# A change to a kernel

A Trainium2 kernel in raw Bass. Each change is traced through the code before it is run; then its result is given, and at the end why.

## The inputs

From the reference program:

~~~python
kernel_name = 'mk_adj_ffn_d2_adj_r2_99be3e'
~~~

The reference program's inputs, by name, type and shape:

~~~text
x: float32 [32, 256, 128]
adj: float32 [256, 256]
L0_gnn_bias_in: float32 [256, 128]
L0_gnn_bias_out: float32 [256, 128]
L0_gnn_gate_w_in: float32 [128, 1]
L0_gnn_gate_b_in: float32 [256, 1]
L0_gnn_gate_w_out: float32 [128, 1]
L0_gnn_gate_b_out: float32 [256, 1]
L0_gnn_loop_gate: float32 [128, 1]
L0_ffn_W1: float32 [128, 512]
L0_ffn_b1: float32 [512]
L0_ffn_Wg: float32 [512, 8]
L0_ffn_bg: float32 [8]
L0_ffn_Wd: float32 [8, 512, 128]
L0_ffn_bd: float32 [8, 128]
L1_gnn_Wg0: float32 [128, 128]
L1_gnn_bg0: float32 [128]
L1_gnn_Wg1: float32 [128, 128]
L1_gnn_bg1: float32 [128]
L1_gnn_Wih: float32 [4, 512, 128]
L1_gnn_Whh: float32 [4, 512, 128]
L1_gnn_bih: float32 [4, 512]
L1_gnn_bhh: float32 [4, 512]
L1_ffn_router_w: float32 [8, 128]
L1_ffn_w1: float32 [8, 341, 128]
L1_ffn_w2: float32 [8, 128, 341]
L1_ffn_w3: float32 [8, 341, 128]
~~~

## The kernel

This version passes the check below. Parts that the changes do not touch are left out, as marked.

~~~python
from contextlib import ExitStack, contextmanager
import concourse.bass as bass
from concourse import mybir
P = 128
F32 = mybir.dt.float32
I32 = mybir.dt.int32
U32 = mybir.dt.uint32
ALU = mybir.AluOpType
ACT = mybir.ActivationFunctionType
AX_X = mybir.AxisListType.X
PE_ENGINE = mybir.EngineType.PE
DVE_ENGINE = mybir.EngineType.DVE
SP_ENGINE = mybir.EngineType.SP
LN_EPS = 1e-5
RSQRT_MAGIC = 0x5F3759DF
TOPK_EPS = 1e-9
BANK = 512
QUAD = 32
# ... lines 19 to 25 left out
        self.tr, self.xt, self.h, self.act, self.lg = tr, xt, h, act, lg
# ... lines 27 to 35 left out
def build(nc, x, adj_t, bias_io, gate_w, gate_b, w1, b1, wg, bg, wd, bd, g0_w, g0_b, g1_w, g1_b, wih_t, whh_t, bih, bhh,
          router_t, up_t, down_t, out):
    TOK, D = x.shape
    NTILE = TOK // P
    N = adj_t.shape[0]
    MC = N // P
    E = router_t.shape[1]
    HID = w1.shape[1]
    KH = HID // P
# ... lines 45 to 48 left out
    GATES = 4
    assert D == P and E == 8 and MC == 2 and MAX_SKIP == 4 and HC * KU == UP
    HALVES = 2
    NH = NTILE // HALVES
    NSLOT0 = NTILE + E
    PARTS = ((0, 3 * NH // 4), (3 * NH // 4, 3 * NH // 2), (3 * NH // 2, NTILE))
# ... lines 55 to 58 left out
    BATCHES = ((0, NH), (NH, NH + NH // 2), (NH + NH // 2, NTILE))
# ... lines 60 to 63 left out
    with ExitStack() as ctx:
        def sb(name, shape, dt=F32):
            return ctx.enter_context(nc.sbuf_tensor("sb_" + name, shape, dt))
        def sem(name):
            return ctx.enter_context(nc.semaphore(name))
        DR = D + 4
# ... lines 70 to 74 left out
        X = sb("X", [P, NTILE, D])
        R1 = sb("R1", [P, NH * DR + NH * D])
        R2 = sb("R2", [P, NTILE * D])
        R3 = sb("R3", [P, 6 * BANK])
        XN = R1[:, 0:NTILE * D].rearrange("p (t d) -> p t d", d=D)
        XR = R1[:, 0:NH * DR].rearrange("p (t d) -> p t d", d=DR)
        xn = [sb(f"xn{u}", [P, 8, D]) for u in range(2)]
        XS = sb("XS", [P, 2 * 8 * DR])
        xt = [sb(f"xt{u}", [P, 8 * P]) for u in range(2)]
        ident = sb("ident", [P, P])
        before = sb("before", [P, P])
# ... lines 86 to 111 left out
        wih_sb = sb("wih_sb", [P, MAX_SKIP, GATES * P])
        whh_sb = sb("whh_sb", [P, MAX_SKIP, GATES * P])
        bih_sb = sb("bih_sb", [P, MAX_SKIP * GATES])
        bhh_sb = sb("bhh_sb", [P, MAX_SKIP * GATES])
        lb_sb = sb("lb_sb", [P, MAX_SKIP * GATES])
        rt_sb = sb("rt_sb", [P, E])
        ST = sb("ST", [P, NTILE, 6])
        MEAN = sb("MEAN", [P, NTILE])
        RSTD = sb("RSTD", [P, NTILE])
        ln_t = sb("ln_t", [P, 4, NTILE])
        ln_i = sb("ln_i", [P, NTILE], I32)
        ln_p = sb("ln_p", [P, 4, NTILE // 2])
        minus_half = sb("minus_half", [P, NTILE // 2])
        LG = sb("LG", [P, NTILE, E])
        NMR = sb("NMR", [P, NTILE])
        GT = sb("GT", [P, NTILE])
        dest_i = sb("dest_i", [P, 2, NTILE], I32)
        tile_e = sb("tile_e", [P, max(NSLOT0, NS)], I32)
        slot_k = sb("slot_k", [P, NS])
        slot_gate = sb("slot_gate", [P, NS])
        slot_row = sb("slot_row", [P, NS], I32)
        pause_p = sb("pause_p", [P, 1])
        bank = [ctx.enter_context(nc.psum_tensor(f"bank{i}", [P, BANK], F32)) for i in range(8)]
        def view(region, at, *shape):
            n = 1
            for s in shape:
                n *= s
            names = "abcd"[:len(shape)]
            v = region[:, at:at + n]
            if len(shape) == 1:
                return v
            return v.rearrange(f"p ({' '.join(names)}) -> p {' '.join(names)}", **dict(zip(names, shape)))
# ... lines 144 to 204 left out
        rb, rd = route_sems("b1", True), route_sems("d1", False)
# ... lines 206 to 212 left out
        class RouteSpace:
            def __init__(self, region, at, region2=None, at2=0, nt=NH):
# ... lines 215 to 217 left out
                self.oh = [view(region, at + k * n, E, nt) for k in range(2)]
                self.mask, self.tot = (view(region, at + k * n, E, nt) for k in (2, 3))
                self.cum, self.rank, self.w1, self.w2 = (view(region2, at2 + k * n, E, nt) for k in range(4))
                self.tables = region[:, at:at + 4 * n]
                self.exps = self.oh[1]
        space = {(0, b): RouteSpace(R2, 2 * KH * BANK, nt=hi - lo) for b, (lo, hi) in enumerate(PARTS)}
        space |= {
                 (1, 0): RouteSpace(XS, 0), (1, 1): RouteSpace(R2, 7 * 8 * D, nt=NH // 2),
                 (1, 2): RouteSpace(R3, 4 * KU * P, nt=NH // 2)}
# ... lines 227 to 233 stand in the diff
        te1 = te[:, 0:NS]
        assert NS <= HALVES * NSLOT0
        def by_token(v):
            return v.rearrange("p e t -> p (e t)").rearrange("p (t e) -> p t e", e=E)
# ... lines 238 to 242 left out
        b2_tr, b2_xt, b2_h, b2_act, b2_y, b2_yo = (sem("b2_" + n) for n in "tr xt h act y yo".split())
# ... lines 244 to 255 left out
        F = [view(R2, 0, N, NH // MC), view(R1, NH * DR, N, NH // MC)]
        WK = NH * P
        axt = [view(R2, WK + u * BANK, BANK) for u in range(2)]
        hb = [view(R2, WK + (2 + u) * BANK, BANK) for u in range(2)]
        h1 = [view(R2, WK + (4 + u) * BANK, BANK) for u in range(2)]
        zs = [view(R2, WK + (6 + u) * BANK, 4, P) for u in range(2)]
        l_x, l_g, l_act, l_ig, l_fc, l_c, l_tc, l_h = (sem("l_" + n) for n in "x g act ig fc c tc h".split())
        gb = [[view(R2, WK + (u * GATES + k) * BANK, BANK) for k in range(GATES)] for u in range(2)]
        cst = [view(R3, u * BANK, BANK) for u in range(2)]
        tcs = [view(R3, (2 + u) * BANK, BANK) for u in range(2)]
        hst = [view(R3, (4 + u) * BANK, BANK) for u in range(2)]
# ... lines 267 to 284 stand in the diff
        d2_up_in = [sem(f"d2_up_in{j}") for j in range(8)]
        d2_meta, d2_meta_step = sem("d2_meta"), sem("d2_meta_step")
        RING = 7
        d2_out = [sem(f"d2_out{i}") for i in range(RING)]
        sl = [view(R3, u * KU * P, KU * P) for u in range(2)]
        hm = [view(R3, (2 + u) * KU * P, KU * P) for u in range(2)]
# ... lines 291 to 293 left out
        xe = [view(XS, u * 8 * DR, 8, DR) for u in range(2)]
        yd = [view(R2, i * 8 * D, 8, D) for i in range(RING)]
# ... lines 296 to 302 left out
        GH = NH // MC
        Fb = [f.rearrange("p n b -> p b n") for f in F]
        lstm_steps = []
# ... lines 306 to 312 left out
        NL = len(lstm_steps)
        assert all(cw * GH <= BANK for p, t, s, w0, cw in lstm_steps)
        SCATTER_STEP = 13
        def nodes_of(half, p, t, w0, cw):
            first = w0 * p + t
            return F[half][:, first:first + (cw - 1) * p + 1:p, :]
        def gates_of(t):
            return (0, 2, 1, 3) if t > 0 else (0, 2, 3)
        gates_before, sums_before = [0], [0]
        for step in lstm_steps:
            gates_before.append(gates_before[-1] + len(gates_of(step[1])))
            sums_before.append(sums_before[-1] + (step[1] > 0))
        def inputs_done(n):
            p, t, s, w0, cw = lstm_steps[n]
# ... lines 327 to 367 left out
        def _(sp):
# ... lines 369 to 414 left out
            def d2_load(g):
                u = g % 2
                if g >= 2:
                    sp.wait_ge(d2_tr, 2 * (g - 1))
                    sp.wait_ge(d2_meta, g - 1)
                sp.dma_start(xe[u], rows_of(expert_in, GROUPS[g], 8)).then_inc(d2_in[u], 16)
            def d2_weights(g, first=0, end=8):
# ... lines 422 to 425 left out
                for j in range(first, end):
                    if g > 0:
                        sp.wait_ge(d2_h, 8 * g - 7 + j)
                    elif j == 4:
                        sp.wait_ge(l_g, HALVES * gates_before[NL])
# ... lines 431 to 452 left out
            sp.wait_ge(rd.tiles, 1)
# ... lines 454 to 458 left out
            for g in range(1, ND2):
                if g + 1 < ND2 and g + 1 not in READY:
                    d2_load(g + 1)
                if g == READY[0]:
                    sp.wait_ge(rd.tiles, 2)
                elif g == READY[1]:
                    sp.wait_ge(rd.tiles, 3)
# ... lines 466 to 485 left out
        def _(pool):
            def step(ins):
                ins.then_inc(pool_step, 1)
                n_pool[0] += 1
                pool.wait_ge(pool_step, n_pool[0])
# ... lines 491 to 498 left out
            step(pool.memset(ones[:, :], 1.0))
            step(pool.affine_select(out=before[:, :], in_=ones[:, :], compare_op=ALU.is_gt, fill=0.0, base=0,
# ... lines 501 to 503 left out
            pool.iota(pair_row[:, :], [[2, NTILE]], base=PADS, channel_multiplier=2 * NTILE, allow_small_or_imprecise_dtypes=True)
            pool.iota(open_row_b[:, :], [[P, E]], base=OPEN0 * P, channel_multiplier=0, allow_small_or_imprecise_dtypes=True)
            pool.iota(open_row[:, :], [[P, E]], base=CLOSED1 * P, channel_multiplier=0, allow_small_or_imprecise_dtypes=True)
            pool.iota(pad_row[:, :], [[P, NS]], base=0, channel_multiplier=1, allow_small_or_imprecise_dtypes=True)
            pool.iota(iota_s[:, :], [[1, CLOSED1]], base=0, channel_multiplier=0,
                      allow_small_or_imprecise_dtypes=True).then_inc(const_ready, 1)
            def ln_finish(lo, hi, negated, done):
                me, ve, mo, vo = (ST[:, lo:hi, i] for i in (1, 2, 4, 5))
                s, d, v, t = (ln_p[:, i, 0:hi - lo] for i in range(4))
                pool.tensor_tensor(s, me, mo, ALU.add)
                pool.tensor_tensor(d, me, mo, ALU.subtract)
                step(pool.tensor_tensor(v, ve, vo, ALU.add))
                pool.tensor_scalar(MEAN[:, lo:hi], s, 0.5, None, ALU.mult)
                pool.tensor_scalar(v, v, 1.0 / D, LN_EPS, ALU.mult, ALU.add)
                step(pool.tensor_scalar(d, d, 0.5, None, ALU.mult))
                step(pool.tensor_tensor(d, d, d, ALU.mult))
                step(pool.tensor_tensor(v, v, d, ALU.add))
                ins = pool.tensor_tensor(RSTD[:, lo:hi], v, minus_half[:, 0:hi - lo], ALU.pow)
                if negated:
                    step(ins)
                    step(pool.tensor_tensor(t, MEAN[:, lo:hi], RSTD[:, lo:hi], ALU.mult))
                    ins = pool.tensor_scalar(NMR[:, lo:hi], t, -1.0, None, ALU.mult)
                ins.then_inc(done, 1)
            for g in range(1, NA):
                if (batch_of(g, LN_BATCHES), g) in ((1, 1), (2, 2), (3, 5)):
                    first, end = LN_BATCHES[batch_of(g, LN_BATCHES)]
                    pool.wait_ge(a_st, end)
# ... lines 531 to 534 left out
                for t in range(8 * g, 8 * g + 8):
                    ins = pool.tensor_scalar(XN[:, t, :], X[:, t, :], MEAN[:, t:t + 1], RSTD[:, t:t + 1],
# ... lines 537 to 543 left out
            def scatter_b(b):
# ... lines 545 to 547 left out
                lo, hi = PARTS[b]
# ... lines 549 to 562 left out
            def scatter_d():
                pool.wait_ge(rd.dest, 1)
                for t in range(NH):
                    pool.wait_ge(l_h, NL + SCATTER_STEP + (NL - 1 - SCATTER_STEP) * t // NH)
# ... lines 567 to 571 left out
            def gather(lo, hi, done):
# ... lines 573 to 577 left out
                for t in range(lo, hi):
                    i = t - NH
                    if t < NH:
                        pool.wait_ge(b2_h, min(KH * (done + 1) + 5 * (t - lo) // 8, KH * NB2))
                    elif i < 3 * NGH:
                        pool.wait_ge(c1_h, i // 3 + 1)
                    else:
                        pool.wait_ge(l_h, i - 3 * NGH + 1)
# ... lines 586 to 602 left out
            def rows_in(b):
                pool.wait_ge(rd.dest, b + 1)
                lo, hi = BATCHES[b]
                for i in range(2 * (hi - lo)):
                    t, k = lo + i // 2, i % 2
                    pool.wait_ge(d2_h, IN_AT[b - 1] + 5 * i // 8)
# ... lines 609 to 622 left out
            for i in range(HOME_MORE, 8 * ND2):
                pool.wait_ge(d2_h, min(HOME_REST + 5 * (i - HOME_MORE) // 8, 8 * ND2))
                rows_home(i)
        @block.scalar
        def _(act):
            def copy_xt(r, g, u):
                act.wait_ge(r.tr, g + 1)
                act.activation(xt[u][:, 0:BANK], bank[u][:, :], ACT.Copy).then_inc(r.xt, 1)
# ... lines 631 to 636 left out
            def z_copy(g):
                if g >= 2:
                    act.wait_ge(z_z, g - 1)
                for h in range(2):
                    act.wait_ge(z_tr, 2 * g + h + 1)
                    act.activation(zt[g % 2][:, h * BANK:(h + 1) * BANK], bank[h][:, :], ACT.Copy).then_inc(z_xt, 1)
            def z_part_copy(i):
# ... lines 644 to 647 left out
                rows = 2 * QUAD * (end - first)
                act.activation(zp[0:rows, :], bank[6][0:rows, :], ACT.Copy).then_inc(z_pc, 1)
            def z_tanh(i):
                first, end = GATE_BATCHES[i]
                act.wait_ge(z_zb, 2 * i + 2)
                act.activation(th[:, 8 * first:8 * end, :], zb[:, 8 * first:8 * end, :], ACT.Tanh, scale=0.5).then_inc(z_th, 1)
# ... lines 654 to 688 left out
            def b1_copy(b):
                act.wait_ge(rb.tr, b + 1)
                act.activation(xt[b // 2 % 2][:, b % 2 * BANK:(b % 2 + 1) * BANK], bank[b % 2][:, :], ACT.Copy).then_inc(rb.xt, 1)
# ... lines 692 to 696 left out
            def b1_part_copy(b):
# ... lines 698 to 700 left out
                act.activation(part_sb[b % 2], bank[6][:, :], ACT.Copy).then_inc(b1_part_sb, 1)
            def route_copies(layer, r, b, source):
                w = space[layer, b]
                n = flat(w.rank).shape[1]
                act.wait_ge(r.ranks, b + 1)
                act.activation(flat(w.rank), source[:, 0:n], ACT.Copy)
                act.activation(flat(w.tot), source[:, n:2 * n], ACT.Copy).then_inc(r.ranks_sb, 1)
            def route_exp(layer, r, half):
                w = space[layer, half]
                act.wait_ge(r.flat, 2 * half + 1)
                act.activation(w.exps, w.exps, ACT.Exp).then_inc(r.flat, 1)
# ... lines 712 to 757 left out
            def r_copy(half, g, source):
                n = half * NGH + g
                act.wait_ge(rd.tr, n + 1)
                if g >= 2:
                    act.wait_ge(rd.lg, n - 1)
                act.activation(r_cols[half][g % 2], source[:, :], ACT.Copy).then_inc(rd.xt, 1)
            def g_mixed(half, i):
# ... lines 765 to 768 left out
                act.activation(axt[i % 2], bank[0][:, :], ACT.Copy).then_inc(c1_axc, 1)
# ... lines 770 to 779 left out
            def g_act(half):
                for i in range(NGH + 3):
# ... lines 782 to 784 left out
                        g_out(half, i - 3)
                    if 1 <= i <= NGH:
                        g_relu(half, i - 1)
# ... lines 788 to 793 stand in the diff
                g_act(half)
                for n, (p, t, s, w0, cw) in enumerate(lstm_steps):
                    c = cw * GH
                    steps0, gates0 = half * NL, half * gates_before[NL]
                    if n >= 2:
                        act.wait_ge(l_h, steps0 + n - 1)
                    for i, k in enumerate(gates_of(t)):
# ... lines 801 to 818 stand in the diff
                act.activation(yd[i // 8][:, i % 8, :], bank[6 + i % 2][:, 0:D], ACT.Copy,
                               scale=slot_gate[:, i:i + 1]).then_inc(d2_yo, 1)
            def r_norm(g):
# ... lines 822 to 824 left out
                for t in range(4 * g, 4 * g + 4):
                    q = NH + t
                    ins = act.activation(XR[:, t, 0:D], X[:, q, :], ACT.Identity, scale=RSTD[:, q:q + 1],
                                         bias=NMR[:, q:q + 1])
                ins.then_inc(rd.xn, 1)
            def r_store(i):
                g = LG_AT[i]
                act.wait_ge(d2_y, i - 1)
                act.activation(LG[:, NH + 4 * g:NH + 4 * g + 4, :],
                               bank[6 + i % 2][:, P:P + 4 * E].rearrange("p (j e) -> p j e", e=E), ACT.Copy).then_inc(rd.st, 1)
            def d2_act(i):
                g, j = i // 8, i % 8
                if i in R_AT:
                    r_copy(1, R_AT[i], bank[1])
                act.wait_ge(d2_h, i + 1)
                if i >= 2:
                    act.wait_ge(d2_m, i - 1)
                act.activation(sl[j % 2][0:HC, :], bank[2 + 2 * (j % 2)][0:HC, 0:KU * P], ACT.Silu).then_inc(d2_silu, 1)
                if j == 2 and g > 0:
                    d2_rows(g, 1)
                if j == 6 and g + 1 < ND2:
                    d2_rows(g + 1, 0)
                if i in LG_AT:
                    r_store(i)
                if 2 <= i < ROWS_ON_ACT + 2:
                    rows_out(i - 2)
                if i in XN_ACT_AT:
                    r_norm(XN_ACT_AT[i])
                for b, at in ROUTE_AT.items():
                    if i == at + 2:
# ... lines 855 to 862 stand in the diff
        def _(pe):
            def load_experts(first, n):
                _, r = nc.values_load_multi_w_load_instructions(
# ... lines 866 to 873 left out
            def z_transposes(g):
                for h in range(2):
# ... lines 876 to 881 left out
                    if g >= 4:
                        pe.wait_ge(rb.xt, 2 * ((g - 4) // 2) + h + 1)
                    for j in range(4):
                        tr = pe.transpose(bank[h][:, j * P:(j + 1) * P], XN[:, 8 * g + 4 * h + j, :], ident[:, :])
                    tr.then_inc(z_tr, 1)
# ... lines 887 to 897 left out
            def z_gates(i):
                first, end = GATE_BATCHES[i]
                rows = 2 * QUAD * (end - first)
# ... lines 901 to 903 left out
                for j in range(4):
                    tr = pe.transpose(bank[7][:, j * P:j * P + rows], zp[0:rows, j * P:(j + 1) * P], ident[0:rows, 0:rows])
                tr.then_inc(z_lg, 1)
# ... lines 907 to 935 left out
            def transposes4(g, u, r, rows, ready):
                pe.wait_ge(*ready)
                if not known_below(g, 2):
                    pe.wait_ge(r.xt, g - 1)
                for j in range(4):
                    tr = pe.transpose(bank[u][:, j * P:(j + 1) * P], rows[u][:, j, :], ident[:, :])
                tr.then_inc(r.tr, 1)
            def hidden(r, g, u):
                pe.wait_ge(r.xt, g + 1)
# ... lines 945 to 949 left out
            def rank(layer, r, b, target):
                m = flat(space[layer, b].mask)
                n = m.shape[1]
                pe.wait_ge(r.mask, b + 1)
                pe.matmul(target[:, 0:n], before[:, :], m, start=True, stop=True)
                pe.matmul(target[:, n:2 * n], ones[:, :], m, start=True, stop=True).then_inc(r.ranks, 1)
            def b1_transposes(b):
                pe.wait_ge(rb.xn, b // 2 + 1)
                pe.wait_ge(z_xt, min(8 + 4 * (b // 2), 2 * NA) - 1 + b % 2)
                if b >= 2:
                    pe.wait_ge(rb.xt, b - 1)
                for j in range(4):
                    tr = pe.transpose(bank[b % 2][:, j * P:(j + 1) * P], XN[:, 4 * b + j, :], ident[:, :])
                tr.then_inc(rb.tr, 1)
            def b1_up(b, c):
                n = KH * b + c
                if c == 0:
                    pe.wait_ge(rb.xt, b + 1)
# ... lines 968 to 981 left out
            def b1_logits(b):
# ... lines 983 to 987 left out
                for j in range(4):
                    tr = pe.transpose(bank[7][:, j * P:(j + 1) * P], part_sb[b % 2][:, j * P:(j + 1) * P], ident[:, :])
                tr.then_inc(rb.lg, 1)
# ... lines 991 to 1041 left out
            pe.wait_ge(rb.xt, NG)
# ... lines 1043 to 1069 left out
            def t_transposes(half, g, target):
                if g == 0:
                    pe.wait_ge(l_h, (half + 1) * NL)
                for j in range(4):
                    tr = pe.transpose(target[:, j * P:(j + 1) * P],
                                      Fb[half][:, MC * g + j // MC, j % MC * P:(j % MC + 1) * P], ident[:, :])
                tr.then_inc(t_tr, 1)
            def r_transposes(half, g, target):
                if half == 0:
                    pe.wait_ge(rd.xn, g + 1)
                elif g in XN_DVE_AT.values():
                    pe.wait_ge(rd_xn_dve, list(XN_DVE_AT.values()).index(g) + 1)
                else:
                    pe.wait_ge(rd.xn, NGH + list(XN_ACT_AT.values()).index(g) + 1)
                for j in range(4):
                    tr = pe.transpose(target[:, j * P:(j + 1) * P], XR[:, 4 * g + j, 0:D], ident[:, :])
                tr.then_inc(rd.tr, 1)
            def r_logits(half, g, target, at):
                pe.wait_ge(rd.xt, half * NGH + g + 1)
# ... lines 1089 to 1091 left out
                mm.then_inc(rd.lg, 1)
# ... lines 1093 to 1127 left out
            for half in range(HALVES):
                if half > 0:
                    pe.wait_ge(l_act, gates_before[NL - 1])
                for i in range(NGH + 3):
# ... lines 1132 to 1142 left out
                    if half > 0 and i == 1:
                        pe.wait_ge(l_act, gates_before[NL])
                        t_transposes(0, 0, bank[4])
                        t_transposes(0, 1, bank[5])
                    if half > 0 and i >= 3 and i % 2 == 1:
                        if i >= 5:
                            pe.wait_ge(rd.xt, i - 3)
                        r_transposes(0, i - 3, bank[5])
                        r_transposes(0, i - 2, bank[6])
                    if half > 0 and i >= 4 and i % 2 == 0:
                        if i >= 6:
                            pe.wait_ge(rd.st, i - 4)
# ... lines 1155 to 1160 left out
                for n, (p, t, s, w0, cw) in enumerate(lstm_steps):
                    c = cw * GH
                    steps0, gates0 = half * NL, half * gates_before[NL]
                    xin = nodes_of(half, p, t, w0, cw)
                    if n >= 2:
                        pe.wait_ge(l_act, gates0 + gates_before[n - 1])
                    if half > 0 and n == 1:
                        pe.wait_ge(t_x, NGH)
# ... lines 1169 to 1176 stand in the diff
                    for k in gates_of(t):
                        mm = pe.matmul(bank[4 * s + k][:, 0:c].rearrange("p (w b) -> p w b", b=GH),
                                       wih_sb[:, p - 1, k * P:(k + 1) * P], xin, start=True, stop=(t == 0))
                        if t == 0:
                            mm.then_inc(l_g, 1)
                    if t > 0:
                        pe.wait_ge(l_h, steps0 + n - 1)
                        for k in gates_of(t):
                            pe.matmul(bank[4 * s + k][:, 0:c], whh_sb[:, p - 1, k * P:(k + 1) * P],
# ... lines 1186 to 1195 stand in the diff
                pe.wait_ge(d2_up_in[j], 16 * (g + 1))
                if not straight:
                    pe.wait_ge(d2_m, i - 1)
                for part in range(2):
                    for c in range(KU):
                        mm = pe.matmul(bank[2 + 2 * (j % 2) + part][0:HC, c * P:(c + 1) * P],
                                       wst[j][:, part * UP + c * HC:part * UP + (c + 1) * HC],
                                       xt[u][:, j * P:(j + 1) * P], start=True, stop=True)
                mm.then_inc(d2_h, 1)
# ... lines 1205 to 1213 left out
            def d2_pe(i):
                g, j = i // 8, i % 8
                if i - 2 == 8 * READY[0]:
                    pe.wait_ge(rd.tiles, 2)
                if i - 2 == 8 * (READY[1] + 1):
                    pe.wait_ge(rd.tiles, 3)
                if i >= 2:
                    er = load_experts(slot_of(i - 2), 1)
                if i in R_AT:
                    r = R_AT[i]
                    if r == 0:
                        pe.wait_ge(t_x, 2 * NGH)
# ... lines 1226 to 1235 stand in the diff
                    if i == at + RANK_STEP:
                        pe.wait_ge(d2_xt, 2 * g + 2)
                        rank(1, rd, b, bank[0])
                    if i == at + RANK_STEP + 2:
                        pe.wait_ge(rd.ranks_sb, b + 1)
                if j == 6 and g + 1 < ND2:
                    d2_transposes(g + 1, 0)
                if i in LG_AT:
                    pe.wait_ge(d2_yo, i - 3)
# ... lines 1245 to 1256 stand in the diff
            for j in (6, 7):
                d2_down(8 * (ND2 - 1) + j, j, er[j - 6], False)
        @block.vector
        def _(dve):
            def L(ins):
                link(dve, ins)
            def ln_finish(lo, hi):
                me, ve, mo, vo = (ST[:, lo:hi, i] for i in (1, 2, 4, 5))
                s, d, v, t = (ln_t[:, i, 0:hi - lo] for i in range(4))
# ... lines 1266 to 1272 left out
                guess = ln_i[:, 0:hi - lo]
# ... lines 1274 to 1302 left out
            def z_gate(i):
                first, end = GATE_BATCHES[i]
                lo, hi = 8 * first, 8 * end
                dve.wait_ge(z_th, i + 1)
                dve.tensor_scalar(sg[:, lo:hi, :], th[:, lo:hi, :], 0.5, 0.5, ALU.mult, ALU.add).then_inc(z_s, 1)
                dve.wait_ge(z_s, i + 1)
                dve.tensor_tensor(us[:, lo:hi], sg[:, lo:hi, 0], sg[:, lo:hi, 1], ALU.add).then_inc(z_us, 1)
            def a_bias(g):
                dve.wait_ge(z_us, batch_of(g, GATE_BATCHES) + 1)
                dve.wait_ge(a_c2, g + 1)
                for j in range(8):
                    ins = dve.scalar_tensor_tensor(t1[:, j, :], bias_sb[:, j % MC, 0, :], sg[:, 8 * g + j, 0:1], q2[:, j, :],
                                                   ALU.mult, ALU.add)
                ins.then_inc(a_qs, 1)
            def a_sum(g):
                dve.wait_ge(a_mixed, MC * g + MC)
                dve.wait_ge(a_qs, g + 1)
                for j in range(8):
                    ins = dve.scalar_tensor_tensor(t1[:, j, :], bank[4 + j % MC][:, j // MC * D:(j // MC + 1) * D],
# ... lines 1322 to 1341 left out
            def b1_store(b):
                dve.wait_ge(rb.lg, b + 1)
                rows = LG[:, 4 * b:4 * b + 4, :]
                dve.tensor_reduce(rows, bank[7][:, :].rearrange("p (j c q) -> p j q c", c=KH, q=QUAD)[:, :, 0:E, :],
                                  AX_X, ALU.add).then_inc(b1_sum, 1)
                dve.wait_ge(b1_sum, b + 1)
                dve.tensor_tensor(rows, rows, bcast(bg_sb[:, :], 1, 4), ALU.add).then_inc(rb.st, 1)
# ... lines 1349 to 1352 left out
            dve.scalar_tensor_tensor(NMR[:, 0:8], MEAN[:, 0:8], -1.0, RSTD[:, 0:8], ALU.mult, ALU.mult).then_inc(a_ln, 1)
# ... lines 1354 to 1381 left out
            def t_add(half, g, source):
                n = half * NGH + g
                xv = X[:, 4 * n:4 * n + 4, :]
                dve.wait_ge(t_tr, n + 1)
                dve.tensor_tensor(xv, source[:, :].rearrange("p (a b) -> p a b", b=P), xv, ALU.add).then_inc(t_x, 1)
            def t_stats(half, g):
                n = half * NGH + g
                dve.wait_ge(t_x, n + 1)
                for t in range(4 * n, 4 * n + 4):
                    ins = dve.bn_stats(ST[:, t, :], X[:, t, :])
                ins.then_inc(t_ln, 1)
# ... lines 1393 to 1403 left out
            def r_store(half, g, n, source):
                dve.wait_ge(rd.lg, half * NGH + g + n)
                t = half * NH + 4 * g
                dve.tensor_copy(LG[:, t:t + 4 * n, :],
                                source[:, 0:4 * n * E].rearrange("p (j e) -> p j e", e=E)).then_inc(rd.st, n)
            class Places:
# ... lines 1410 to 1417 left out
                def scores(self):
# ... lines 1419 to 1422 left out
                    dve.tensor_tensor(by_token(w.exps), lg, bcast(top, 2, E), ALU.subtract).then_inc(r.flat, 1)
# ... lines 1424 to 1433 left out
                def chosen(self, k):
# ... lines 1435 to 1439 left out
                    if k == self.K - 1:
                        if self.K == 2:
                            ins = dve.tensor_tensor(w.mask, w.oh[0], w.oh[1], ALU.add)
# ... lines 1443 to 1449 left out
                def weights(self, part):
                    w, lo, hi = self.w, self.lo, self.hi
                    ex = by_token(w.exps)
                    den, p1, e1, p2 = (self.wt(i) for i in range(4))
                    if part == 0:
                        dve.wait_ge(self.r.flat, 2 * self.b + 2)
                        L(dve.tensor_reduce(den, ex, AX_X, ALU.add))
                        L(dve.reciprocal(p1, den))
# ... lines 1458 to 1465 stand in the diff
                        L(dve.reciprocal(den, den))
                        L(dve.tensor_tensor(p1, p1, den, ALU.mult))
                        L(dve.tensor_tensor(p2, p2, den, ALU.mult))
                    else:
                        meta = self.rows_in
                        L(dve.tensor_copy(meta[:, :, D], p1))
                        L(dve.tensor_tensor(meta[:, :, D + 1], p2, p1, ALU.subtract))
                        L(dve.tensor_copy(meta[:, :, D + 2], e1))
                        L(dve.tensor_copy(meta[:, :, D + 3], pair_row[:, lo:hi]))
                def rows(self, k):
                    w = self.w
                    L(dve.tensor_tensor(w.w2, w.oh[k], w.w1, ALU.mult))
                    L(dve.tensor_reduce(dest_f[:, k, 0:self.nt], w.w2.rearrange("p e t -> p t e"), AX_X, ALU.add))
                    if k == self.K - 1:
                        dve.tensor_copy(dest_i[:, 0:self.K, self.lo:self.hi],
                                        dest_f[:, 0:self.K, 0:self.nt]).then_inc(self.r.dest, 1)
            class OpenPlaces(Places):
# ... lines 1483 to 1486 left out
                def counts(self, part):
# ... lines 1488 to 1528 left out
                    elif b == 1:
# ... lines 1530 to 1538 left out
                        if skip:
                            rows = float(P * skip[1])
# ... lines 1541 to 1569 left out
                def passed(self, first, end, ends):
                    m = end - first
                    seen = self.w.tables[:, 0:m * E].rearrange("p (s e) -> p s e", e=E)
# ... lines 1573 to 1579 left out
                def table(self):
# ... lines 1581 to 1590 left out
                    rows = slice(first, known)
# ... lines 1592 to 1598 left out
                    dve.tensor_copy(tile_e[:, at:at + known - first], te[:, rows]).then_inc(self.r.tiles, 1)
# ... lines 1600 to 1609 left out
            in_d = [OpenPlaces(1, b, rd, 2, tiles, tiles[1] // 4, open_row[:, :], te1, table_d,
# ... lines 1611 to 1678 left out
            def b2_dve(g, k, u, first, last):
# ... lines 1680 to 1688 left out
                for j in range(4):
                    ins = dve.tensor_tensor(yb[u][:, j, :], bank[6 + u][:, j * P:(j + 1) * P],
# ... lines 1691 to 1713 left out
            def g_bias1(half, i):
                n = half * NGH + i
                dve.wait_ge(c1_z, n + 1)
                if n >= 2:
# ... lines 1718 to 1723 stand in the diff
                        g_bias1(half, i - 2)
                    if half > 0 and 2 <= i < NGH:
                        t_add(0, i, bank[4])
                    if half > 0 and i >= 3 and i % 2 == 1:
                        r_norm(0, i - 3, rd.xn)
                        r_norm(0, i - 2, rd.xn)
                    if 1 <= i <= NGH:
                        g_bias0(half, i - 1)
                    if half > 0 and i == 1:
                        t_add(0, 0, bank[4])
                        t_add(0, 1, bank[5])
                        t_stats(0, 0)
                        t_stats(0, 1)
                    if half > 0 and 2 <= i < NGH:
                        t_stats(0, i)
                    if i + 2 < NGH:
                        g_norm(half, i + 2)
                    if half > 0 and i >= 4 and i % 2 == 0:
# ... lines 1742 to 1770 stand in the diff
                        in_d[0].keys(0)
                    if half > 0 and n == 2:
                        in_d[0].chosen(0)
                    if half > 0 and n == 3:
                        in_d[0].second()
                    if half > 0 and n == 4:
# ... lines 1777 to 1796 stand in the diff
                        b3_tile(NH + n)
                    if half == 0 and n == NL - 3:
                        b3_finish(1)
# ... lines 1800 to 1831 left out
            def d2_route(p, step):
# ... lines 1833 to 1850 left out
                elif step in (10, 11):
                    p.rows(step - 10)
                elif step == 12:
                    p.table()
                elif step == 13 and p.b == 1:
                    p.carries()
            for part in range(3):
                d2_slots(0, part)
            for g in range(ND2):
# ... lines 1860 to 1867 stand in the diff
                    dve.tensor_tensor(hm[j % 2][0:HC, :], sl[j % 2][0:HC, :], bank[3 + 2 * (j % 2)][0:HC, 0:KU * P],
                                      ALU.mult).then_inc(d2_m, 1)
                    if i in T_AT:
                        t_add(1, T_AT[i], bank[1])
                    if i == ROWS_ON_ACT + 2:
# ... lines 1873 to 1880 stand in the diff
                        r_norm(1, XN_DVE_AT[i], rd_xn_dve)
                    for b, at in ROUTE_AT.items():
                        if at <= i < at + 14:
                            d2_route(in_d[b], i - at)
# ... lines 1885 to 1894 left out
def layouts(i):
# ... lines 1896 to 1898 left out
    E, H, C = i["L1_ffn_w1"].shape
    S, G4, Dh = i["L1_gnn_Wih"].shape
# ... lines 1901 to 1903 left out
    return dict(
# ... lines 1905 to 1909 left out
        w1=c(i["L0_ffn_W1"]), b1=c(i["L0_ffn_b1"].reshape(-1, 128).T), wg=c(i["L0_ffn_Wg"]), bg=c(i["L0_ffn_bg"]),
# ... lines 1911 to 1932 left out
~~~

## The check

Each version is built for the chip and then run in the instruction-level simulator with its race detector on. The run must end, and the outputs must be finite and agree with the reference within bounds. A version can fail by a data race, a semaphore race, a deadlock, NaN or inf, wrong values, a read of memory that it has not written, or a refusal by the build. The simulator fills memory that was never written with NaN and refuses most reads of bytes that still belong to an earlier tile.

## Change 1, to the kernel above

~~~diff
--- before.py
+++ after.py
@@ -227,7 +227,7 @@
         small = sb("small", [P, 13, E])
         carry = sb("carry", [P, 3, E])
         for b in range(len(BATCHES)):
-            space[1, b].exps = space[1, b].w2
+            space[1, b].exps = space[1, b].w2 if b > 0 else view(R2, 0, E, NH)
         wts = sb("wts", [P, 4, NH])
         dest_f = sb("dest_f", [P, 2, NH])
         te = sb("te", [P, HALVES * NSLOT0])
@@ -267,18 +267,18 @@
         t_tr, t_x, t_ln, t_rstd = (sem("t_" + n) for n in "transposed added stats rstd".split())
         r_cols = [[b[:, u * BANK:(u + 1) * BANK] for u in range(2)]
                   for b in (xt[1], xn[1][:, :, :].rearrange("p t d -> p (t d)"))]
-        T_AT = {1: 1, 2: 2, 3: 3, 4: 4, 5: 5, 6: 6, 7: 7}
-        XN_ACT_AT = {7: 0, 9: 2, 15: 7}
-        XN_DVE_AT = {8: 1, 10: 3, 12: 4, 13: 5, 14: 6}
-        R_AT = {10: 0, 11: 1, 12: 2, 13: 3, 16: 4, 17: 5, 18: 6, 19: 7}
+        T_AT = {1: 0, 2: 1, 3: 2, 4: 3, 5: 4, 6: 5, 7: 6, 8: 7}
+        XN_ACT_AT = {8: 0, 10: 2, 16: 7}
+        XN_DVE_AT = {9: 1, 11: 3, 13: 4, 14: 5, 15: 6}
+        R_AT = {11: 0, 12: 1, 13: 2, 14: 3, 17: 4, 18: 5, 19: 6, 20: 7}
         LG_AT = {i + 1: g for i, g in R_AT.items()}
-        ROUTE_AT = {1: 16, 2: 32}
+        ROUTE_AT = {1: 17, 2: 33}
         RANK_STEP, RANK_COPY_STEP = 4, 5
-        HOME_FIRST, LN_AT, IN_AT, HOME_MORE, HOME_REST = 24, (2, 6), (27, 48), 29, 68
+        HOME_FIRST, LN_AT, IN_AT, HOME_MORE, HOME_REST = 25, (3, 7), (28, 49), 30, 69
         ND2 = NS // 8
         D3_GROUPS = (READY[1] + 1, 3 * NH // 8 + 1, ND2)
         D3_ADDS = (12, 10, 8, 7, 6, 5, 4, 3)
-        ROWS_ON_ACT = 44
+        ROWS_ON_ACT = 52
         d2_in = [sem("d2_in0"), sem("d2_in1")]
         d2_tr, d2_xt, d2_h, d2_silu, d2_m, d2_y, d2_yo = (
             sem("d2_" + n) for n in "tr xt h silu m y yo".split())
@@ -788,6 +788,12 @@
                     if half > 0 and i >= 3 and i % 2 == 1:
                         r_copy(0, i - 3, bank[5])
                         r_copy(0, i - 2, bank[6])
+            def d2_rows(g, h):
+                act.wait_ge(d2_tr, 2 * g + h + 1)
+                if g >= 2:
+                    act.wait_ge(d2_h, 8 * (g - 1))
+                source = bank[h] if g == 0 else bank[0]
+                act.activation(xt[g % 2][:, h * BANK:(h + 1) * BANK], source[:, :], ACT.Copy).then_inc(d2_xt, 1)
             funcs = (ACT.Sigmoid, ACT.Sigmoid, ACT.Tanh, ACT.Sigmoid)
             for half in range(HALVES):
                 act.wait_ge(b3_x, (half + 1) * NH)
@@ -801,18 +807,18 @@
                         act.wait_ge(l_g, gates0 + gates_before[n] + i + 1)
                         act.activation(gb[s][k][:, 0:c], bank[4 * s + k][:, 0:c], funcs[k],
                                        bias=lb_sb[:, (p - 1) * GATES + k:(p - 1) * GATES + k + 1]).then_inc(l_act, 1)
+                    if half > 0 and n == NL - 1:
+                        d2_rows(0, 0)
                     act.wait_ge(l_c, steps0 + n + 1)
                     act.activation(tcs[s][:, 0:c], cst[s][:, 0:c], ACT.Tanh).then_inc(l_tc, 1)
-                    if half > 0 and n == 7:
+                    if half > 0 and n == 8:
+                        route_copies(1, rd, 0, bank[5])
+                    if half > 0 and n == 10:
                         route_exp(1, rd, 0)
-                    if half > 0 and n == 8:
-                        route_copies(1, rd, 0, bank[1])
-                act.wait_ge(l_h, (half + 1) * NL)
-            def d2_rows(g, h):
-                act.wait_ge(d2_tr, 2 * g + h + 1)
-                if g >= 2:
-                    act.wait_ge(d2_h, 8 * (g - 1))
-                act.activation(xt[g % 2][:, h * BANK:(h + 1) * BANK], bank[0][:, :], ACT.Copy).then_inc(d2_xt, 1)
+                    if half > 0 and n == NL - 1:
+                        d2_rows(0, 1)
+                if half == 0:
+                    act.wait_ge(l_h, NL)
             def rows_out(i):
                 act.wait_ge(d2_y, i + 1)
                 act.wait_ge(d2_meta, i // 8 + 1)
@@ -855,8 +861,6 @@
                         route_exp(1, rd, b)
                     if i == at + RANK_COPY_STEP:
                         route_copies(1, rd, b, bank[0])
-            d2_rows(0, 0)
-            d2_rows(0, 1)
             for i in range(8 * ND2):
                 d2_act(i)
         @block.tensor
@@ -1169,8 +1173,8 @@
                         pe.wait_ge(rd.xt, NGH)
                         pe.wait_ge(rd.st, NGH)
                     if half > 0 and n == 8:
-                        rank(1, rd, 0, bank[1])
-                    if half > 0 and n == 10:
+                        rank(1, rd, 0, bank[5])
+                    if half > 0 and n == 11:
                         pe.wait_ge(rd.ranks_sb, 1)
                     if t == 0 and inputs_done(n) > 0:
                         pe.wait_ge(l_h, steps0 + inputs_done(n))
@@ -1186,10 +1190,11 @@
                                       hst[s][:, 0:c], start=False, stop=True).then_inc(l_g, 1)
             def d2_transposes(g, h):
                 pe.wait_ge(d2_in[g % 2], 16 * (g // 2 + 1))
-                if 2 * g + h > 0:
+                if g > 0:
                     pe.wait_ge(d2_xt, 2 * g + h)
+                target = bank[h] if g == 0 else bank[0]
                 for j in range(4):
-                    tr = pe.transpose(bank[0][:, j * P:(j + 1) * P], xe[g % 2][:, 4 * h + j, 0:D], ident[:, :])
+                    tr = pe.transpose(target[:, j * P:(j + 1) * P], xe[g % 2][:, 4 * h + j, 0:D], ident[:, :])
                 tr.then_inc(d2_tr, 1)
             def d2_up(i, j, u, g, straight):
                 pe.wait_ge(d2_xt, 2 * g + j // 4 + 1)
@@ -1226,10 +1231,14 @@
                     else:
                         pe.wait_ge(rd.xt, NGH + r)
                     r_transposes(1, r, bank[1])
+                if i == 1:
+                    pe.wait_ge(l_act, HALVES * gates_before[NL])
                 d2_up(i, j, g % 2, g, i < 2)
                 if j == 2 and g > 0:
                     d2_transposes(g, 1)
                 if i in T_AT:
+                    if T_AT[i] == 0:
+                        pe.wait_ge(d2_xt, 2)
                     pe.wait_ge(t_x, NGH + T_AT[i])
                     t_transposes(1, T_AT[i], bank[1])
                 for b, at in ROUTE_AT.items():
@@ -1245,12 +1254,11 @@
                     r_logits(1, LG_AT[i], bank[6 + j % 2], P)
                 if i >= 2:
                     d2_down(i - 2, j, er[0], i < 4)
-            pe.wait_ge(l_act, HALVES * gates_before[NL])
+            pe.wait_ge(l_act, gates_before[NL] + gates_before[NL - 1])
+            d2_transposes(0, 0)
+            d2_transposes(0, 1)
             pe.wait_ge(rd.tiles, 1)
             pe.wait_ge(up_in, 16 * KU)
-            t_transposes(1, 0, bank[1])
-            d2_transposes(0, 0)
-            d2_transposes(0, 1)
             for i in range(8 * ND2):
                 d2_pe(i)
             er = load_experts(slot_of(8 * ND2 - 2), 2)
@@ -1458,8 +1466,8 @@
                         if self.K == 1:
                             L(dve.tensor_copy(GT[:, lo:hi], p1))
                         else:
-                            L(dve.tensor_tensor(w.w1, w.oh[1], ex.rearrange("p t e -> p e t"), ALU.mult))
-                            L(dve.tensor_reduce(p2, w.w1.rearrange("p e t -> p t e"), AX_X, ALU.add))
+                            L(dve.tensor_tensor(w.cum, w.oh[1], ex.rearrange("p t e -> p e t"), ALU.mult))
+                            L(dve.tensor_reduce(p2, w.cum.rearrange("p e t -> p t e"), AX_X, ALU.add))
                     elif part == 1:
                         L(dve.tensor_tensor(p2, p2, p1, ALU.mult))
                         L(dve.scalar_tensor_tensor(den, p1, TOPK_EPS, p2, ALU.add, ALU.add))
@@ -1718,6 +1726,32 @@
                     dve.wait_ge(c1_g, n - 1)
                 dve.tensor_tensor(zs[i % 2], bank[2][:, :].rearrange("p (a b) -> p a b", b=P),
                                   bcast(g1b_sb[:, :], 1, 4), ALU.add).then_inc(c1_zc, 1)
+            def l_cell(half, n):
+                p, t, s, w0, cw = lstm_steps[n]
+                c = cw * GH
+                gi, gf, gg = (gb[s][k][:, 0:c] for k in range(3))
+                cc = cst[s][:, 0:c]
+                seen = half * gates_before[NL] + gates_before[n]
+                dve.wait_ge(l_act, seen + 2)
+                if t == 0:
+                    dve.tensor_tensor(cc, gi, gg, ALU.mult).then_inc(l_c, 1)
+                else:
+                    dve.tensor_tensor(gi, gi, gg, ALU.mult).then_inc(l_ig, 1)
+                    dve.wait_ge(l_act, seen + 3)
+                    dve.tensor_tensor(gf, gf, cc, ALU.mult).then_inc(l_ig, 1)
+                    dve.wait_ge(l_ig, 2 * (half * sums_before[NL] + sums_before[n]) + 2)
+                    dve.tensor_tensor(cc, gi, gf, ALU.add).then_inc(l_c, 1)
+            def l_out(half, n):
+                p, t, s, w0, cw = lstm_steps[n]
+                c = cw * GH
+                go, tc = gb[s][3][:, 0:c], tcs[s][:, 0:c]
+                dve.wait_ge(l_act, half * gates_before[NL] + gates_before[n] + len(gates_of(t)))
+                dve.wait_ge(l_tc, half * NL + n + 1)
+                if t == p - 1:
+                    dve.tensor_tensor(nodes_of(half, p, t, w0, cw), go.rearrange("p (w b) -> p w b", b=GH),
+                                      tc.rearrange("p (w b) -> p w b", b=GH), ALU.mult).then_inc(l_h, 1)
+                else:
+                    dve.tensor_tensor(hst[s][:, 0:c], go, tc, ALU.mult).then_inc(l_h, 1)
             for half in range(HALVES):
                 for i in range(NGH + 3):
                     if 2 <= i < NGH + 2:
@@ -1742,29 +1776,13 @@
                         r_store(0, i - 4, 2, bank[7])
                 for u in range(2):
                     dve.wait_ge(b2_out[u], 16 * (NB2 // 2))
-                for n, (p, t, s, w0, cw) in enumerate(lstm_steps):
-                    c = cw * GH
+                l_cell(half, 0)
+                for n in range(NL):
                     if half == 0 and n >= NL - 2:
                         g_norm(1, n - (NL - 2))
-                    gi, gf, gg, go = (gb[s][k][:, 0:c] for k in range(GATES))
-                    cc, tc = cst[s][:, 0:c], tcs[s][:, 0:c]
-                    steps0, seen = half * NL, half * gates_before[NL] + gates_before[n]
-                    dve.wait_ge(l_act, seen + 2)
-                    if t == 0:
-                        dve.tensor_tensor(cc, gi, gg, ALU.mult).then_inc(l_c, 1)
-                    else:
-                        dve.tensor_tensor(gi, gi, gg, ALU.mult).then_inc(l_ig, 1)
-                        dve.wait_ge(l_act, seen + 3)
-                        dve.tensor_tensor(gf, gf, cc, ALU.mult).then_inc(l_ig, 1)
-                        dve.wait_ge(l_ig, 2 * (half * sums_before[NL] + sums_before[n]) + 2)
-                        dve.tensor_tensor(cc, gi, gf, ALU.add).then_inc(l_c, 1)
-                    dve.wait_ge(l_act, seen + len(gates_of(t)))
-                    dve.wait_ge(l_tc, steps0 + n + 1)
-                    if t == p - 1:
-                        dve.tensor_tensor(nodes_of(half, p, t, w0, cw), go.rearrange("p (w b) -> p w b", b=GH),
-                                          tc.rearrange("p (w b) -> p w b", b=GH), ALU.mult).then_inc(l_h, 1)
-                    else:
-                        dve.tensor_tensor(hst[s][:, 0:c], go, tc, ALU.mult).then_inc(l_h, 1)
+                    l_out(half, n)
+                    if n + 1 < NL:
+                        l_cell(half, n + 1)
                     if half > 0 and n == 0:
                         in_d[0].scores()
                     if half > 0 and n == 1:
@@ -1777,20 +1795,17 @@
                         in_d[0].keys(1)
                     if half > 0 and n == 5:
                         in_d[0].chosen(1)
-                    if half > 0 and n == 8:
-                        in_d[0].weights(0)
                     if half > 0 and n == 9:
-                        in_d[0].weights(1)
-                        in_d[0].weights(2)
-                    if half > 0 and n == 10:
                         for part in range(3):
                             in_d[0].counts(part)
-                    if half > 0 and n == 11:
+                    if half > 0 and n == 10:
                         in_d[0].places()
                         in_d[0].rows(0)
+                    if half > 0 and n == 11:
+                        for part in range(3):
+                            in_d[0].weights(part)
+                        in_d[0].rows(1)
                     if half > 0 and n == 12:
-                        in_d[0].rows(1)
-                    if half > 0 and n == 13:
                         in_d[0].table()
                         L(dve.tensor_copy(te1[:, CLOSED1:NS], iota_s[:, 0:E]))
                     if half == 0 and n < NH:
@@ -1860,8 +1875,6 @@
                 dve.wait_ge(d2_meta, g + 1)
                 for j in range(8):
                     i = 8 * g + j
-                    if i == 0:
-                        t_add(1, 0, bank[1])
                     dve.wait_ge(d2_silu, i + 1)
                     if i >= 2:
                         dve.wait_ge(d2_y, i - 1)
@@ -1873,8 +1886,6 @@
                         dve.wait_ge(d2_yo, ROWS_ON_ACT)
                     if i >= ROWS_ON_ACT + 2:
                         d2_rows_out(i - 2)
-                    if i == 0:
-                        t_stats(1, 0)
                     if i in T_AT:
                         t_stats(1, T_AT[i])
                     if i in XN_DVE_AT:
~~~

### Trace

1. The diff, hunk by hunk.
- `space[1, 0].exps` moves from `w2` (in XS) to `view(R2, 0, E, NH)`. Batches 1 and 2 keep `w2`.
- T_AT, XN_ACT_AT, XN_DVE_AT, R_AT, ROUTE_AT, HOME_*, LN_AT and IN_AT move one step later. T_AT gains group 0, and ROWS_ON_ACT goes from 44 to 52.
- ACT: `d2_rows` is defined earlier. `d2_rows(0, 0)` and `(0, 1)` go around the last tanh, with g = 0 reading bank[h]. Rank copies come from bank[5] at n == 8 and exp is at n == 10. The half-1 `l_h` wait goes.
- PE: `rank` targets bank[5], with the `ranks_sb` wait at n == 11. `d2_transposes(0, h)` goes to bank[h] after a weaker `l_act` wait. A full `l_act` wait stands at i == 1 and a `d2_xt` wait before group 0.
- DVE: `weights` uses `w.cum` for scratch. `l_cell`/`l_out` replace the inline body, and the route steps of batch 0 are reordered. `t_add(1, 0)` and `t_stats(1, 0)` now come through T_AT.

2. Sizes. XS has 2·8·132 = 2112 columns, and space (1,0) with 8 views of 8·NH fits with NH = 32 (2048). That gives NTILE = 64, NGH = 8, WK = 4096. The new exps is R2[0:256], inside F[0]. Is F[0] still being read? `scores` runs at half 1, n == 0. Before it, DVE ran `t_add(0, 7)`, which waits `t_tr` for every transpose of F[0]. `gb` starts at 4096. `yd[0]` is first written in `rows_out(0)`, long after `weights`. No overlap in time.

3. Does the new order in batch 0 keep its data? `rows(0)` at n == 10 writes `w2`, no longer exps. `weights` at n == 11 writes `cum`, while `rows(1)` needs `w1` and `oh[1]`. `rd.flat` reaches 2 from ACT at n == 10. `rd.dest` rises in `rows(1)`, after `weights(2)` has written the metadata, so the scatter sees it. Whether `places` is the last reader of `cum`, and where `d2_route` places `weights` for batches 1 and 2, stands in lines left out.

4. Bank 5. `rank` at n == 8 writes columns 0:512 of bank[5]. PE waited for `rd.xt` at NGH at n == 1, so the `r_copy` reads of bank[5] are over. Its next LSTM use is s = 1, k = 1 with t > 0. The step list is left out. The old pair (bank[1], wait at 10) and the new one (bank[5], wait at 11) fit alternating s. ACT copies after `ranks` reaches 1; DVE `counts` follows at n == 9. No cycle: ACT at n == 8 needs `l_c` 9, given by `l_cell(8)` in DVE iteration 7.

5. `l_cell(n+1)` now follows `l_out(n)` directly, which is the same cell/out sequence as before with the extra work after it. The `seen` counts and `l_ig` values are unchanged.

6. End of half 1. PE waits `gates_before[NL] + gates_before[NL-1]`, so the gates of step NL-2 (banks 0..3 if the last s is 1) have been read. The existing `pe.wait_ge(l_act, gates_before[NL - 1])` between halves agrees with that. ACT waits for `d2_tr` 1 before its last tanh. Can that cycle? `d2_in` needs `scatter_d`, whose last wait is NL + 13 + (NL-14)·31//32, at most 2NL-1, and `l_out(NL-2)` supplies that. The SP lines around the first load are left out.

7. Does dropping `l_h` on ACT expose R3? The first Silu writes `sl[0]`, which lies over `cst`. ACT already waited for the last `l_c`, and `l_out` reads `gb` and `tcs`, not `cst`. `d2_up(0)` writes banks 2 and 3, and `d2_up(1)` writes 4 and 5 only after the full `l_act`. Group 0's transpose into bank[1] waits for `d2_xt` 2 and `l_h` 2NL.

8. T_AT by hand. PE i = 1 transposes group 0 and DVE i = 1 adds it. PE i = 2 waits `t_x` NGH + 1. DVE i = 2 wants `d2_y` 1, which comes from `d2_down(0)` later in PE i = 2, and that is not blocked. At i = 8 group 7 is last, and R_AT at 11 needs `t_x` 16, supplied by DVE i = 8.

9. ROUTE_AT goes from 16 to 17, while the `j` positions in the loops do not move. Who holds bank[0] between rank and copy?
- Before, for batch 1: `rank` at PE i = 20, ACT copy at i = 21, PE wait for `ranks_sb` at i = 22. At i = 22, j == 6, and the wait stands in front of `d2_transposes(3, 0)`.
- Now: `rank(1, rd, 1, bank[0])` at i = 21 (j = 5), the ACT copy at i = 17 + 5 = 22, and the PE wait at i = 23 (j = 7).
- At PE i = 22, `if j == 6 and g + 1 < ND2: d2_transposes(g + 1, 0)` runs first. It waits for `d2_in[1]` and `d2_xt` ≥ 6. ACT gave `d2_xt` 6 in `d2_rows(2, 1)` at i = 18, so neither holds back for the rank copy. It writes bank[0] columns 0:512.

10. Which value does ACT then read? In `d2_act(22)` the line `if j == 6 and g + 1 < ND2: d2_rows(g + 1, 0)` precedes the ROUTE loop and waits for `d2_tr` 7, the completion of exactly those transposes. Only then does `route_copies(1, rd, 1, bank[0])` read columns 0:128 as `rank` and 128:256 as `tot`. `r.ranks` ≥ 2 is long satisfied. So on every schedule ACT copies transposed token values in place of ranks and counts.

11. Is this also a race? The transposes are ordered before ACT's read by `d2_tr`. The next writer of bank[0], at i = 26, follows the `ranks_sb` wait at i = 23. The accesses are ordered and only the content is wrong. Batch 2 repeats it: rank at 37 (j = 5), transposes and copy at 38 (j = 6), wait at 39.

12. Consequence. `counts`, `places` and `rows` of batches 1 and 2 build destinations and the tile table from fractional activations. Tokens of half 1 go to wrong or shared expert rows, and tiles get wrong experts. The garbage is finite at its source. A bad index could instead leave a row unwritten (NaN) or go out of bounds; the lines on bounds and buffers are left out.

13. Weighing. Batch 0's rearrangement and the LSTM tail close on printed waits. The one-step shift of ROUTE_AT against the fixed j == 6 transposes destroys the rank results in bank[0] before they are copied, on every schedule. The forecast is finite but wrong outputs, with NaN or an out-of-bounds access as lesser possibilities.

Verdict before the run: it gives wrong values (chance of passing: 4 in 100).

### Result

The version failed with a data race.

~~~text
RaceCondition: Single-core race (core 0)
WRITE(sb_R3) without proper synchronization with prior op READ(sb_R3) which is Activation instruction #750, but this WRITE is only synchronized with Activation instructions through #749.
Prior Instruction I-5209 : ACT Activation wait:S[l_c]>=72 out=[dt.float32@sb_R3_set+1536:[[3072, 128], [1, 512]]] in=[dt.float32@sb_R3_set+512:[[3072, 128], [1, 512]], 0, 1, 0] func=ActivationFunctionType.Tanh  update:S[l_tc]++1
Current Instruction I-5215 : ACT Activation wait:S[d2_h]>=2 out=[dt.float32@sb_R3_set+384:[[3072, 114], [1, 384]]] in=[dt.float32@bank4_set:[[512, 114], [1, 384]], 0, 1, 0] func=ActivationFunctionType.Silu  update:S[d2_silu]++1
~~~

## Trying a fix

ACT #750, the tanh of step NL-1, reads `cst[1]`, R3 columns 512:1024. The Silu of i = 1 writes `sl[1]`, columns 384:768, but is ordered only behind ACT through #749. `l_c` covers the tanh's input, not the tanh's own read; queue order does not cover it. The change set this off by limiting the `l_h` wait to half 0. Waiting for 2·NL = 72 restores the order: `l_out(NL-1)` follows `l_tc` 72. Placed after `d2_rows(0, 1)`, it keeps the early copies. Step 9's fault also remains: PE transposes at i = 22 and 38 overwrite the ranks in `bank[0]`. `ROUTE_AT` at 16 and 32 puts the `ranks_sb` wait before them.

~~~diff
--- before.py
+++ after.py
@@ -273,5 +273,5 @@
         R_AT = {11: 0, 12: 1, 13: 2, 14: 3, 17: 4, 18: 5, 19: 6, 20: 7}
         LG_AT = {i + 1: g for i, g in R_AT.items()}
-        ROUTE_AT = {1: 17, 2: 33}
+        ROUTE_AT = {1: 16, 2: 32}
         RANK_STEP, RANK_COPY_STEP = 4, 5
         HOME_FIRST, LN_AT, IN_AT, HOME_MORE, HOME_REST = 25, (3, 7), (28, 49), 30, 69
@@ -818,6 +818,5 @@
                     if half > 0 and n == NL - 1:
                         d2_rows(0, 1)
-                if half == 0:
-                    act.wait_ge(l_h, NL)
+                act.wait_ge(l_h, (half + 1) * NL)
             def rows_out(i):
                 act.wait_ge(d2_y, i + 1)
~~~

The last tanh completes before `l_h` reaches 72, so both Silu buffers are free; `l_out(NL-1)` needs nothing behind the new wait, so no cycle forms. With route starts 16 and 32, rank copies run at 21 and 37, before the transposes at 22 and 38. The fourth logit store, at ACT i = 15, still precedes DVE step 16. The main risk is left-out route code using `cum` or tied to the other shifted steps. Chance of passing: 80 in 100.

The patched version passed the check.

The pass, in the simulator and not on a chip, confirms the two edits together. The first cures the race but orders more than needed: by the printed code a wait for `l_tc` at 72 would cover the tanh's read, while `l_h` at 72 also makes the first Silu wait for `l_out(NL-1)`, giving up that overlap. The second gives up the one-step shift of `ROUTE_AT`; no run tested it alone, so the rank fault rests on the printed lines.

## Why change 1 failed

An earlier read by an ACT compute instruction counts as finished for a later ACT write only through a semaphore wait or an explicit drain; the message applies that rule. Before the change, the `l_h` wait that closed each half supplied it, since `l_out` waits for `l_tc` before raising `l_h`. Neither `d2_xt` 1 nor full `l_act` replaces it on the way to the second Silu: both are raised before the last tanh.

On a chip this pair is probably harmless. The Trainium skill's PSUM page gives ScalarE a strict FIFO queue, its ScalarE page gives about 93 ns of overlap between back-to-back ACTIVATEs, and the 512-column copy of `d2_rows(0, 1)` and the first Silu lie between. That is inference, not run.

The trace in hindsight. Step 7 is wrong. It saw that "The first Silu writes `sl[0]`, which lies over `cst`", then closed with "ACT already waited for the last `l_c`". `l_c` says that `cst` is written, not that the tanh has finished reading it. The instruction checked was `l_out`, which does not read `cst`; the last tanh, which does, was never tested, nor was `sl[1]`. The printed views `u * BANK` and `u * KU * P` show the overlap, and no printed path to `d2_h` 2 awaits `l_tc` 72 or `l_h` 72.

Steps 9 to 11 hold on recount. The first run did not reach that second fault, since the race at i = 1 comes first. In the patched version batch 1's copy falls at i = 21 and the `ranks_sb` wait at i = 22 stands ahead of the transposes, as before the change. Step 13 therefore ranked a later fault first and took the LSTM tail as closed.

To carry over. When a wait at the end of a phase is removed and its buffer is reused, list every reader of the old bytes, including those on the writer's own engine, and find, on the path to each new write, a wait that each reader's completion must satisfy; for a compute reader, a wait for a later compute instruction on its engine or an explicit drain of that engine serves too. A wait for the data's producer does not cover its readers.
